# A change to a kernel

A Trainium2 kernel in raw Bass for eight cores. Each change is traced through the code before it is run; then its result is given, and at the end why.

## The inputs

From the reference program:

~~~python
kernel_name = 'mk_xattn_ffn_d2_seqx_r8_2c94a7'
~~~

The reference program's inputs, by name, type and shape, before any split over the cores:

~~~text
x: float32 [32, 128, 128]
ctx_1024: float32 [32, 128, 128]
L0_xattn_Wq: float32 [128, 128]
L0_xattn_bq: float32 [128]
L0_xattn_Wk: float32 [128, 128]
L0_xattn_bk: float32 [128]
L0_xattn_Wv: float32 [128, 128]
L0_xattn_bv: float32 [128]
L0_xattn_Wo: float32 [128, 128]
L0_xattn_bo: float32 [128]
L0_ffn_clip_x: float32 [1]
L0_ffn_clip_down: float32 [1]
L0_ffn_w_gate: float32 [352, 128]
L0_ffn_w_up: float32 [352, 128]
L0_ffn_w_down: float32 [128, 352]
L1_xattn_Wq: float32 [128, 128]
L1_xattn_Wk: float32 [128, 128]
L1_xattn_Wv: float32 [128, 128]
L1_xattn_bv: float32 [128]
L1_xattn_Wo: float32 [128, 128]
L1_xattn_bo: float32 [128]
L1_ffn_gate_w: float32 [16, 128]
L1_ffn_expert_bias: float32 [16]
L1_ffn_w1: float32 [16, 128, 128]
L1_ffn_w2: float32 [16, 128, 128]
L1_ffn_w3: float32 [16, 128, 128]
L1_ffn_sw1: float32 [128, 128]
L1_ffn_sw2: float32 [128, 128]
L1_ffn_sw3: float32 [128, 128]
~~~

## The kernel

This version passes the check below. Parts that the changes do not touch are left out, as marked.

~~~python
from contextlib import ExitStack, contextmanager
import concourse.bass as bass
from concourse import mybir
F32 = mybir.dt.float32
F16 = mybir.dt.float16
BF16 = mybir.dt.bfloat16
ALU = mybir.AluOpType
ACT = mybir.ActivationFunctionType
AX = mybir.AxisListType
P = 128
B = 32
S = 128
D = 128
H = 16
DK = D // H
HG = 4
NG = H // HG
CB = 4
CT = CB * S
# ... lines 20 to 22 left out
OB = B // CORES
NT = B * S
INNER = 352
ROWS = [128, 128, 96]
NI = len(ROWS)
E = 16
TOPK = 4
R = HG * DK
MROW = 3 * R
VW = DK + 1
SCALE = float(DK) ** -0.5
MSCALE = 1024.0
EPS = 1e-5
QMAX = 127.0
# ... lines 37 to 43 stand in the diff
    deepest = max(lag for lag, _ in stages)
    for n in range(count + deepest):
        for lag, stage in stages:
            if 0 <= n - lag < count:
                stage(n - lag, (n - lag) % 2)
def build(nc, x, ctxT, w, consts, outT):
    ds = bass.ds
    with ExitStack() as top:
        def sb(name, shape, dt=F32):
            return top.enter_context(nc.sbuf_tensor(name, shape, dt))
        def sem(name):
            return top.enter_context(nc.semaphore(name))
        X = sb("X", [P, B, D])
# ... lines 57 to 65 left out
        identf = packed[:, 0:P]
# ... lines 67 to 75 left out
        onesf = sb("onesf", [P, P])
        bor = sb("bor", [1, 2, D])
        BVW = sb("BVW", [P, 2, D])
        BO = sb("BO", [P, 2, D])
        HL = sb("HL", [P, 2, 4, CT], F16)
        KD = sb("KD", [P, 2, HG, CT], F16)
        QDW = sb("QDW", [P, 2, NG * HG * CT // 2])
        QD = [QDW[:, u, :].bitcast(F16).rearrange("p (g h t) -> p g h t", g=NG, h=HG) for u in range(2)]
        KPB = sb("KPB", [P, 2, NG, CT], F16)
        KP = [KPB[:, u] for u in range(2)]
        VR = sb("VR", [P, 3, CB, H, VW])
        HOWN = sb("HOWN", [P, NI, CT])
# ... lines 88 to 97 stand in the diff
            nc.vector.tensor_copy(MEAN[:, :], moments[:, b:b + CB, 0])
            nc.vector.tensor_scalar(VAR[:, :], moments[:, b:b + CB, 1], EPS, None, ALU.add).then_inc(step, 1)
            dve.wait_ge(step, 2)
            nc.vector.tensor_tensor(NWS[:, :], RSTD[:, :], RSTD[:, :], ALU.mult).then_inc(step, 1)
            dve.wait_ge(step, 3)
            nc.vector.tensor_tensor(NWS[:, :], NWS[:, :], VAR[:, :], ALU.mult).then_inc(step, 1)
            dve.wait_ge(step, 4)
            nc.vector.tensor_scalar(NWS[:, :], NWS[:, :], -0.5, 1.5, ALU.mult, ALU.add).then_inc(step, 1)
            dve.wait_ge(step, 5)
            nc.vector.tensor_tensor(RSTD[:, :], NWS[:, :], RSTD[:, :], ALU.mult).then_inc(step, 1)
# ... lines 108 to 114 left out
        def k_stores(scratch, u):
            rows = scratch.rearrange("(m n d) t -> m d n t", n=3, d=DK)
            return [(rows[:, :, n, :], HL[:, u, part, :]) for n, part in ((0, k_hi), (2, k_hi), (1, k_lo))]
        def q_stores(scratch, u):
            rows = scratch.rearrange("(m n d) t -> m d n t", n=3, d=DK)
            return [(rows[:, :, n, :], HL[:, u, part, :]) for n, part in ((0, q_hi), (1, q_hi), (2, q_lo))]
# ... lines 121 to 126 left out
        K_PIECE, V_PIECE, XT_PIECE, Q_PIECE = range(4)
# ... lines 128 to 130 left out
        def layer(L):
# ... lines 132 to 136 left out
            if first:
                PIECES = [(4 * c + p - (5 if c else 9), c, p) for c in range(chunks) for p in range(4)]
                PIECES += [(4 * chunks + p - 5, chunks, p) for p in (K_PIECE, V_PIECE)]
            else:
                PIECES = [(-2, 0, XT_PIECE), (-1, 0, Q_PIECE)]
            order = {(c, p): n for n, (_, c, p) in enumerate(PIECES)}
# ... lines 143 to 164 left out
            with ExitStack() as own:
                def osb(name, shape, dt=F32):
                    return own.enter_context(nc.sbuf_tensor(f"{name}{L}", shape, dt))
# ... lines 168 to 176 left out
                if first:
# ... lines 178 to 183 left out
                    spread, last_root = sem("k_spread"), sem("last_root")
# ... lines 185 to 187 left out
                piece_mm, kept, low = (sem(f"{n}_{t}") for n in ("piece_mm", "piece_kept", "low_made"))
                stored_q = [sem(f"q_stored{u}_{t}") for u in range(2)]
                prob_in = [sem(f"probs_operands_loaded{u}_{t}") for u in range(2)]
                s_mm, maxed = sem(f"scores_ready_{t}"), sem(f"maxima_taken_{t}")
                m_turned, m_kept = sem(f"maxima_turned_{t}"), sem(f"maxima_kept_{t}")
                m_in = [sem(f"maxima_row_loaded{u}_{t}") for u in range(2)]
# ... lines 194 to 208 left out
                with nc.Block() as block:
                    @block.sync
                    def _(sp):
                        def load_ctx(c):
                            if c >= 2:
                                sp.wait_ge(piece_mm, order[c - 2, V_PIECE] + 1)
                            col = c % NC
                            sp.dma_start(CX[:, c % 2, :], ctxT[:, col * CT:(col + 1) * CT]).then_inc(cx_in[c % 2], 16)
                        def store(c, piece, stores, done):
                            sp.wait_ge(kept, order[c, piece] + 1)
                            for n, (dst, src) in enumerate(stores):
                                if n == len(stores) - 1:
                                    sp.wait_ge(low, low_order[c, piece] + 1)
                                sp.dma_start(dst, src).then_inc(done, 16)
# ... lines 223 to 226 left out
                        def load_k(c):
                            u = q_slot(c)
                            sp.wait_ge(stored_k[u], 48 * (c // 2 + 1))
                            if c < 2:
                                sp.wait_ge(rows_set[c], 1)
                            else:
                                sp.wait_ge(st_mm, ((c - 1) * CB) * NG)
                            for dst, src in k_loads(k_scratch[u], u):
                                sp.dma_start(dst, src).then_inc(prob_in[u], 16)
                        def load_q(c):
                            u = q_slot(c)
                            sp.wait_ge(stored_q[u], 48 * (c // 2 + 1))
                            if first and c < 2:
                                sp.wait_ge(zeroed[c], 1)
                            elif first:
                                sp.wait_ge(st_mm, ((c - 1) * CB) * NG)
                            for dst, src in q_loads(q_scratch[u], u):
                                sp.dma_start(dst, src).then_inc(prob_in[u], 16)
                        def store_maxima(b):
                            u, tok = q_slot(b // CB), slice(b % CB * S, (b % CB + 1) * S)
                            sp.wait_ge(m_kept, b + 1)
# ... lines 248 to 255 left out
                        for s in range(START, LAST):
# ... lines 257 to 273 left out
                            if first and 0 <= s - 8 < len(ffn_loads):
                                dst, src = ffn_loads[s - 8]
                                sp.dma_start(dst, src).then_inc(ffn_in, 16)
                        if first:
                            load_k(chunks)
                            u = q_slot(chunks)
                            sp.wait_ge(prob_in[u], 16 * (NPROB * (chunks // 2) + 1))
                    @block.gpsimd
                    def _(pool):
                        count = [0]
                        def link(ins):
                            count[0] += 1
                            ins.then_inc(pstep, 1)
                            pool.wait_ge(pstep, count[0])
                        def normalise(which, moments, aggregated, c, out, done):
                            b = slice(c * CB, (c + 1) * CB)
                            full = [P, CB, D]
# ... lines 291 to 301 left out
                            nc.gpsimd.tensor_tensor(out, out, r.unsqueeze(2).to_broadcast(full), ALU.mult).then_inc(done, 1)
                        def normalise_in(c):
                            if c >= 2:
                                pool.wait_ge(piece_mm, order[c - 2, XT_PIECE] + 1)
# ... lines 306 to 309 left out
                        def add_bias(c):
# ... lines 311 to 314 left out
                            nc.gpsimd.tensor_tensor(xs, xs, BO[:, L, :].unsqueeze(1).to_broadcast([P, CB, D]),
                                                    ALU.add).then_inc(biased, 1)
                        def split_weights(n):
# ... lines 318 to 322 left out
                            nc.gpsimd.tensor_tensor(lo, w_raw[:, :], hi, ALU.subtract).then_inc(w_split, 1)
                        def load_weights(n):
# ... lines 325 to 328 left out
                            pool.dma_start(raw[:, 0:E, :], w[a]).then_inc(w_in, 16)
                            pool.dma_start(raw[:, E, :], w[b]).then_inc(w_in, 16)
                        if first:
                            prepare_pool(pool, root)
                            for s in range(START, LAST + 3):
                                if s == -3:
                                    nc.gpsimd.memset(QDW[:, 1, :], 0.0).then_inc(zeroed[1], 1)
# ... lines 336 to 352 left out
                    def _(pe):
                        def piece(c, p):
# ... lines 355 to 357 left out
                            if not first or n >= 4 and (c, p) != (1, V_PIECE):
                                wait(pe, kept, n)
                                wait(pe, low, sum(order[cp] < n for cp in LOWS))
                            if first and (c, p) == (1, V_PIECE):
                                pe.wait_ge(kept, order[0, XT_PIECE] + 1)
# ... lines 363 to 374 left out
                            if p == Q_PIECE:
                                pe.wait_ge(kept, order[c, XT_PIECE] + 1)
# ... lines 377 to 511 left out
                    def _(act):
                        def keep_piece(c, p):
# ... lines 514 to 519 left out
                            if p in (K_PIECE, Q_PIECE):
                                part, bias = (k_hi, 1) if p == K_PIECE else (q_hi, 0)
# ... lines 522 to 539 left out
                        def probs(b, g):
                            act.wait_ge(st_mm, b * NG + g + 1)
                            wait(act, pv, b * NG + g - 3)
                            nc.scalar.activation(PT[:, g, :], bank[2 + g % 2], ACT.Exp, scale=SCALE).then_inc(exped, 1)
                        def keep_maxima(b):
                            act.wait_ge(m_turned, b + 1)
                            wait(act, m_in[b % 2], 16 * (b // 2))
                            nc.scalar.mul(MT[:, b % 2, :], bank[6][0:H, 0:S], -1.0 / MSCALE).then_inc(m_kept, 1)
                        def keep_out_T(b):
                            act.wait_ge(pv, b * NG + NG)
                            wait(act, turned, b - 1)
                            nc.scalar.copy(OT[:, b % 2, :], bank[4]).then_inc(ot_kept, 1)
                        def keep_out_F(b):
                            act.wait_ge(of_turned, b + 1)
                            wait(act, proj, b - 1)
                            nc.scalar.copy(OF[:, b % 2, :], bank[7][:, 0:S]).then_inc(of_kept, 1)
# ... lines 556 to 562 left out
                        for s in range(START, LAST):
# ... lines 564 to 580 left out
                            if first and s == 2:
                                act.wait_ge(biases_mm, 1)
                                nc.scalar.copy(BO[:, :, :], bank[7][:, 0:2 * D]).then_inc(biases_made, 1)
                                act.wait_ge(clips_in, 16 * len(clip_loads))
                                nc.scalar.activation(SIG[:, :], clips[:, :], ACT.Exp, scale=-1.0).then_inc(expd, 1)
# ... lines 586 to 592 left out
                    def _(dve):
                        def stats_in(b):
                            if b % CB == 0:
                                dve.wait_ge(x_in[b // CB], 16)
                            nc.vector.bn_stats(STATS[:, 0, b, :], X[:, b, :]).then_inc(st0, 1)
# ... lines 598 to 600 left out
                        def make_low(c, p):
                            weights = 1 if not first or c == chunks else 0
                            u = q_slot(c)
                            part, bias = (k_hi, 1) if p == K_PIECE else (q_hi, 0)
                            dve.wait_ge(kept, order[c, p] + 1)
                            nc.vector.scalar_tensor_tensor(HL[:, u, part + 1, :], piece_bank(c, p), bqk[:, weights, bias:bias + 1],
                                                           HL[:, u, part, :], ALU.add, ALU.subtract).then_inc(low, 1)
                        def spread_k(c):
                            u = q_slot(c)
                            dve.wait_ge(kept, order[c, K_PIECE] + 1)
# ... lines 611 to 615 left out
                            ins.then_inc(spread, 1)
                        def normalise(b):
# ... lines 618 to 620 left out
                            nc.vector.reciprocal(REC[:, b % 2, :].unsqueeze(2), out[:, :, DK:DK + 1]).then_inc(recd, 1)
                            dve.wait_ge(recd, b + 1)
                            nc.vector.tensor_tensor(OQ[:, b % 2, :].rearrange("p (h d) -> p h d", d=DK), out[:, :, 0:DK],
                                                    REC[:, b % 2, :].unsqueeze(2).to_broadcast([P, H, DK]),
                                                    ALU.mult).then_inc(normed, 1)
                        def maxima(b, half):
# ... lines 627 to 630 left out
                            nc.vector.tensor_reduce(M[:, b % 2, 2 * HG * half:2 * HG * (half + 1)],
                                                    PS[:, at:at + 1024].rearrange("p (h t) -> p h t", t=S),
                                                    AX.X, ALU.max).then_inc(maxed, 1)
                        def residual(b):
# ... lines 635 to 637 left out
                            nc.vector.tensor_tensor(X[:, b, :], bank[7][:, S:S + D], X[:, b, :], ALU.add).then_inc(added, 1)
                        def stats_out(b):
                            dve.wait_ge(added, b + 1)
                            nc.vector.bn_stats(STATS[:, 1, b, :], X[:, b, :]).then_inc(st1, 1)
# ... lines 642 to 748 left out
        def prepare_vector(dve):
# ... lines 750 to 752 left out
            nc.vector.memset(onesf[:, :], 1.0).then_inc(const_made, 1)
# ... lines 754 to 777 left out
        def ffn_weights_vector(dve):
            count = [0]
            def link(ins):
                count[0] += 1
                ins.then_inc(chain, 1)
            def linked():
                dve.wait_ge(chain, count[0])
            def largest():
                dve.wait_ge(ffn_in, 16 * len(ffn_loads))
                dve.wait_ge(padded, 1)
                link(nc.vector.tensor_reduce(SW[:, 0:2 * NI], WR[:, :, :], AX.X, ALU.max, apply_absolute_value=True))
            def largest_down():
                link(nc.vector.tensor_reduce(SW[:, 2 * NI:], WDR[:, :], AX.X, ALU.max, apply_absolute_value=True))
            def scales():
                linked()
                link(nc.vector.tensor_scalar(SW[:, :], SW[:, :], 1.0 / QMAX, None, ALU.mult))
            def inverses():
                linked()
                link(nc.vector.reciprocal(ISW[:, :], SW[:, :]))
            def round_tiles(k):
                def stage():
                    linked()
                    for m in range(k * NI, (k + 1) * NI):
                        rows = WR[0:ROWS[m % NI], m, :]
                        ins = nc.vector.tensor_scalar(rows, rows, ISW[0:ROWS[m % NI], m:m + 1], MAGIC, ALU.mult, ALU.add)
                    link(ins)
                return stage
            def round_down():
                link(nc.vector.tensor_scalar(WDR[:, :], WDR[:, :], ISW[:, 2 * NI:], MAGIC, ALU.mult, ALU.add))
            def clip_tiles():
                linked()
                nc.vector.tensor_scalar(WR[:, :, :], WR[:, :, :], MAGIC, QMAX, ALU.subtract, ALU.min).then_inc(quantised, 1)
            def clip_down():
# ... lines 811 to 826 stand in the diff
            def sigmoid():
# ... lines 828 to 834 stand in the diff
                for i, rows in enumerate(ROWS):
                    nc.tensor.transpose(bank[k][:, P * i:P * i + rows], WR[0:rows, NI * k + i, :], identf[0:rows, 0:rows])
            for i, rows in enumerate(ROWS):
                out = bank[i][:, INNER:INNER + D] if i < NI - 1 else bank[5][0:rows, 0:D]
                nc.tensor.transpose(out, WDR[:, P * i:P * i + rows], identf)
            pe.wait_ge(sd_made, 1)
            nc.tensor.matmul(bank[5][:, D:2 * D], onesf[:, :], sd_diag[:, :], start=True, stop=True).then_inc(w_turned, 1)
        def ffn_weights_act(act):
            act.wait_ge(w_turned, 1)
            for k in range(2):
                nc.scalar.copy(WGT[:, k, :], bank[k][:, 0:INNER])
                nc.scalar.copy(WDT[:, k, :], bank[k][:, INNER:INNER + D])
            nc.scalar.copy(WDT[0:ROWS[-1], NI - 1, :], bank[5][0:ROWS[-1], 0:D])
            nc.scalar.copy(SDB[:, :], bank[5][:, D:2 * D])
        def ffn():
            LAST_TILE = NI - 1
            TURN, MUL = 1, 2
            RING = 4
            up_bank = bank[2:2 + RING]
            with ExitStack() as own:
                def osb(name, shape, dt=F32):
                    return own.enter_context(nc.sbuf_tensor(name, shape, dt))
                QX = osb("QX", [P, 2, CB, D])
                XQ = osb("XQ", [P, 2, CT], BF16)
                SL = osb("SL", [P, RING, CT])
# ... lines 860 to 871 left out
                gate_mm, up_mm, silu = sem("gate_mm"), sem("up_mm"), sem("silu_done")
                hid, hid_last, up_kept = sem("hidden_made"), sem("hidden_last_made"), sem("up_last_kept")
                maxed = sem("hidden_maxed")
                h_rounded, h_clipped, h_ints = sem("h_rounded"), sem("h_clipped"), sem("h_integers")
                h_last, down, step = sem("h_last_integers"), sem("down_mm"), sem("ffn_step")
                def hidden_of(n):
                    return HOWN[:, :, :] if n < OWN else HS[:, n % 2]
                def product_done(eng, m):
                    if m >= 0:
# ... lines 881 to 883 left out
                        else:
                            eng.wait_ge(hid, n * LAST_TILE + i + 1)
# ... lines 886 to 895 left out
                with nc.Block() as block:
                    @block.vector
                    def _(dve):
                        count = [0]
                        def link(ins):
                            count[0] += 1
                            ins.then_inc(step, 1)
                            dve.wait_ge(step, count[0])
# ... lines 904 to 911 left out
                        def product(n, i):
                            m = n * NI + i
                            dve.wait_ge(up_mm, m + 1)
                            dve.wait_ge(silu, m + 1)
                            nc.vector.tensor_tensor(hidden_of(n)[:, i, :], up_bank[m % RING], SL[:, m % RING, :],
                                                    ALU.mult).then_inc(hid, 1)
                        def maxima(n):
                            dve.wait_ge(hid, (n + 1) * LAST_TILE)
# ... lines 920 to 926 left out
                        nc.vector.tensor_reduce(AMX[:, 0, 0:1], CMX[:, :], AX.X, ALU.max).then_inc(x_max, 1)
# ... lines 928 to 931 left out
                        nc.vector.tensor_scalar(SWX[:, :], SW[:, 0:2 * NI], SACT[:, 0:1], None, ALU.mult).then_inc(x_scale, 1)
# ... lines 933 to 945 left out
                        nc.vector.tensor_reduce(AMX[:, 1, 0:1], CMS[:, :], AX.X, ALU.max).then_inc(h_max, 1)
# ... lines 947 to 955 left out
                        nc.vector.tensor_scalar(HQ[0:rows, LAST_TILE, :], last, MAGIC, None, ALU.subtract).then_inc(h_last, 1)
# ... lines 957 to 960 left out
                        dve.wait_ge(down, 1)
# ... lines 962 to 973 left out
                    def _(pool):
                        def clip(n):
                            if n:
                                pool.wait_ge(rounded, n + 1)
                                nc.gpsimd.tensor_scalar(QX[:, n % 2], QX[:, n % 2], MAGIC + QMAX, MAGIC - QMAX - 1.0,
                                                        ALU.min, ALU.max).then_inc(quant, 1)
                        def product(n):
                            m = n * NI + LAST_TILE
                            pool.wait_ge(up_kept, n + 1)
                            if n >= OWN + 2:
                                pool.wait_ge(maxed, n - 1)
                            rows = ROWS[LAST_TILE]
                            nc.gpsimd.tensor_tensor(hidden_of(n)[0:rows, LAST_TILE, :], UL[0:rows, n % 2, :],
                                                    SL[0:rows, m % RING, :], ALU.mult).then_inc(hid_last, 1)
                        chunks_staged([(0, clip), (MUL, product)])
                    @block.tensor
                    def _(pe):
                        def whole_amax(which, part, whole):
                            pe.wait_ge(part, 1)
                            nc.tensor.transpose(amax_bank[0:1, 0:P], AMX[:, which, 0:1], identf).then_inc(amax_row, 1)
# ... lines 994 to 1006 left out
                        def gate_up(*which):
                            def stage(n):
                                for i in which:
                                    m, rows = n * NI + i, ROWS[i]
                                    if i == 0:
                                        pe.wait_ge(xq, n + 1)
                                    if m >= 2:
                                        pe.wait_ge(silu, m - 1)
                                    nc.tensor.matmul(bank[m % 2][0:rows, :], WGT[:, 0, P * i:P * i + rows], XQ[:, n % 2, :],
                                                     start=True, stop=True).then_inc(gate_mm, 1)
                                    up_read(pe, m - RING)
                                    nc.tensor.matmul(up_bank[m % RING][0:rows, :], WGT[:, 1, P * i:P * i + rows],
                                                     XQ[:, n % 2, :], start=True, stop=True).then_inc(up_mm, 1)
                            return stage
# ... lines 1021 to 1025 left out
                        pe.wait_ge(silu, NC * NI)
# ... lines 1027 to 1036 left out
                        ins.then_inc(down, 1)
                        warm(WARM_DOWN)
                    @block.scalar
                    def _(act):
                        def round_input(n):
                            if n >= 2:
                                act.wait_ge(turned, n - 1)
                            xn = XOWN[:, :, :] if n < OWN else X[:, n * CB:(n + 1) * CB, :]
                            nc.scalar.activation(QX[:, n % 2], xn, ACT.Copy, bias=MAGIC, scale=INV[:, 0:1]).then_inc(rounded, 1)
                        def integers(n):
                            act.wait_ge(turned, n + 1)
                            if n >= 2:
                                act.wait_ge(up_mm, (n - 1) * NI)
                            nc.scalar.activation(XQ[:, n % 2, :], bank[6 + n % 2], ACT.Copy, bias=-MAGIC).then_inc(xq, 1)
                        def gate_silu(*which):
                            def stage(n):
                                for i in which:
                                    m, rows = n * NI + i, ROWS[i]
                                    act.wait_ge(gate_mm, m + 1)
                                    product_done(act, m - RING)
                                    nc.scalar.activation(SL[0:rows, m % RING, :], bank[m % 2][0:rows, :], ACT.Silu,
                                                         scale=SWX[0:rows, i:i + 1]).then_inc(silu, 1)
                                    if i == LAST_TILE:
                                        act.wait_ge(up_mm, m + 1)
                                        product_done(act, m - 2 * NI)
                                        nc.scalar.copy(UL[0:rows, n % 2, :], up_bank[m % RING][0:rows, :]).then_inc(up_kept, 1)
                            return stage
                        nc.scalar.activation(RS[:, 0:1], onesf[:, 0:1], ACT.Silu)
                        act.wait_ge(x_scale, 1)
                        chunks_staged([(0, round_input), (MUL, gate_silu(0, 1)), (TURN, integers), (MUL, gate_silu(2))])
                        act.wait_ge(h_scale, 1)
                        for i in range(LAST_TILE):
                            nc.scalar.activation(HOWN[:, i, :], HOWN[:, i, :], ACT.Copy, bias=MAGIC,
                                                 scale=RS[:, i:i + 1]).then_inc(h_rounded, 1)
                        for i in range(LAST_TILE):
                            act.wait_ge(h_clipped, i + 1)
                            nc.scalar.activation(HQ[:, i, :], HOWN[:, i, :], ACT.Copy, bias=-MAGIC).then_inc(h_ints, 1)
        W1, W3, W2 = ([part[:, n * n_w:(n + 1) * n_w].rearrange("p (e i) -> p e i", i=D) for part in (w_hi, w_lo)]
                      for n in range(3))
        def moe():
            TOK = OB * S
# ... lines 1078 to 1085 stand in the diff
                def osb(name, shape, dt=F32):
                    return own.enter_context(nc.sbuf_tensor(name, shape, dt))
                XN = osb("XNR", [P, OB, D])
                XT = osb("XTR", [P, TOK])
                XH, XL = osb("XHR", [P, TOK], F16), osb("XLR", [P, TOK], F16)
                T8 = osb("T8", [P, OB, 8])
# ... lines 1092 to 1115 stand in the diff
                    else:
                        eng.wait_ge(hid_lo_last, j + 1 - POOL_LOWS)
# ... lines 1118 to 1123 stand in the diff
                            nc.tensor.matmul(out, weights[0][:, e, :], hi, start=first, stop=False, skip_group_check=True)
                            nc.tensor.matmul(out, weights[0][:, e, :], lo, start=False, stop=False, skip_group_check=True)
# ... lines 1126 to 1181 stand in the diff
                            down_mm(j)
                    @block.scalar
# ... lines 1184 to 1210 stand in the diff
                            make_hi(j)
                        act.wait_ge(down, EN)
                        nc.scalar.copy(YT[:, :], ybank[:, :]).then_inc(yk, 1)
                        act.wait_ge(yk, 1)
                        act.dma_start(outT, YT[:, :]).then_inc(stored, 16)
                        act.wait_ge(stored, 16)
                    @block.gpsimd
                    def _(pool):
                        own_power(pool, root)
                        for j in range(POOL_LOWS):
                            pool.wait_ge(hid_hi, j + 1)
                            if j >= SLOTS:
                                pool.wait_ge(down, j - SLOTS + 1)
                            make_low(nc.gpsimd, j).then_inc(hid_lo, 1)
                    @block.vector
                    def _(dve):
                        count = [0]
                        def link(ins):
                            count[0] += 1
                            ins.then_inc(chain, 1)
                            dve.wait_ge(chain, count[0])
                        def make_product(j):
                            dve.wait_ge(up_mm, j + 1)
# ... lines 1234 to 1240 stand in the diff
                            if j >= SLOTS:
                                low_made(dve, j - SLOTS)
# ... lines 1243 to 1251 stand in the diff
                        for b in range(OB):
                            nc.vector.tensor_scalar(XN[:, b, :], X[:, b, :], MEAN[:, b:b + 1], RSTD[:, b:b + 1],
                                                    ALU.subtract, ALU.mult).then_inc(xn, 1)
# ... lines 1255 to 1263 stand in the diff
                        link(nc.vector.memset(T8[:, :, TOPK:], -BIG))
                        for b in range(OB):
                            ins = nc.vector.match_replace(CUT[:, b, :], T8[:, b, :], BI[:, b, :], BIG)
                        link(ins)
                        link(nc.vector.tensor_tensor(ABOVE[:, :, :], CUT[:, :, 0:E], BI[:, :, 0:E], ALU.is_equal))
                        link(nc.vector.scalar_tensor_tensor(SC[:, :, :], ABOVE[:, :, :], -BIG, RAW[:, :, :],
                                                            ALU.mult, ALU.add))
                        link(nc.vector.tensor_reduce(CNT[:, :], SC[:, :, :], AX.X, ALU.max))
                        nc.vector.tensor_tensor(SC[:, :, :], SC[:, :, :], CNT[:, :].unsqueeze(2).to_broadcast(full),
                                                ALU.subtract).then_inc(ex, 1)
                        make_product(0)
# ... lines 1275 to 1288 stand in the diff
                                make_product(j + AHEAD)
                        for j in range(POOL_LOWS, EN):
                            dve.wait_ge(hid_hi, j + 1)
                            dve.wait_ge(down, j - SLOTS + 1)
# ... lines 1293 to 1298 stand in the diff
        moe()
def kernel(**inputs):
    import ml_dtypes
    import numpy as np
    import concourse.bacc as bacc
    from concourse.bass_utils import run_bass_kernel_spmd
    a = {k: np.asarray(v) for k, v in inputs.items()}
    i = np.arange(S)
    hidden = i[:, None] <= i[None, :]
# ... lines 1308 to 1315 left out
    shared = {
# ... lines 1317 to 1319 left out
        "clip_x": a["L0_ffn_clip_x"], "clip_down": a["L0_ffn_clip_down"],
# ... lines 1321 to 1328 left out
    for core in range(CORES):
# ... lines 1330 to 1343 left out
~~~

## The check

Each version is built for the chip and then run in the instruction-level simulator with its race detector on. The run must end, and the outputs must be finite and agree with the reference within bounds. A version can fail by a data race, a semaphore race, a deadlock, NaN or inf, wrong values, a read of memory that it has not written, or a refusal by the build. The simulator fills memory that was never written with NaN and refuses most reads of bytes that still belong to an earlier tile. The race detector takes semaphore waits and drains, with what follows from them, as order. Queue order serves between TensorE's matmuls and transposes, except in the row-tile case below; on another engine it does not order a compute instruction's write after an earlier compute instruction's read, whatever the distance. It also counts as data races, when nothing orders them, two engines on one PSUM bank and 32-partition quadrant, reads included; two matmuls from different row tiles of one tiling mode into one bank and quadrant; and two Pool instructions in which different Q7 cores both read or both write the same 16 partitions, the cores being counted from each operand's start partition. A wait on an engine's compute instruction covers its earlier compute instructions. Most reads of SBUF or PSUM bytes last written under another tensor's name are refused, padding included.

## Change 1, to the kernel above

~~~diff
--- before.py
+++ after.py
@@ -37,7 +37,6 @@
 PACKED = P + 8 * D + 6 + HG
 MAGIC = 12582912.0
 BIG = 1e30
-LOSCALE = 2048.0
 def span(n, size):
     return slice(n * size, (n + 1) * size) if isinstance(n, int) else bass.ds(n * size, size)
 def pipeline(stages, count):
@@ -88,10 +87,8 @@
         EXPERTS = E + 1
         n_w = EXPERTS * D
         w_hi, w_lo = (sb(f"experts_{part}", [P, 3 * n_w], F16) for part in ("hi", "lo"))
-        SEL = sb("SEL", [2 * E, E, P], F16)
         GW = sb("GW", [P, E])
         EB = sb("EB", [P, E])
-        sel_col = sb("sel_col", [2 * E, E])
         PS = top.enter_context(nc.psum_tensor("PS", [P, 8 * 512], F32))
         bank = [PS[:, n * 512:(n + 1) * 512] for n in range(8)]
         def chunk_root(dve, moments, b, step):
@@ -811,16 +808,6 @@
                 nc.vector.tensor_scalar(WDR[:, :], WDR[:, :], MAGIC, QMAX, ALU.subtract, ALU.min).then_inc(quantised, 1)
             def diagonal():
                 nc.vector.tensor_scalar(sd_diag[:, :], identf, SW[:, 2 * NI:], None, ALU.mult).then_inc(sd_made, 1)
-            def select_columns():
-                link(nc.vector.scalar_tensor_tensor(sel_col[:, :], identf[0:2 * E, E:2 * E], 1.0 / LOSCALE,
-                                                    identf[0:2 * E, 0:E], ALU.mult, ALU.add))
-            def select(part):
-                def stage():
-                    if part == 0:
-                        linked()
-                    e = slice(part * E // 2, (part + 1) * E // 2)
-                    nc.vector.tensor_copy(SEL[:, e, :], sel_col[:, e].unsqueeze(2).to_broadcast([2 * E, E // 2, P]))
-                return stage
             def sigmoid_sum():
                 dve.wait_ge(expd, 1)
                 link(nc.vector.tensor_scalar(SIG[:, :], SIG[:, :], 1.0, None, ALU.add))
@@ -828,7 +815,7 @@
                 linked()
                 link(nc.vector.reciprocal(SIG[:, :], SIG[:, :]))
             return [largest, largest_down, scales, inverses, round_tiles(0), round_tiles(1), round_down, clip_tiles,
-                    clip_down, diagonal, select_columns, select(0), select(1), sigmoid_sum, sigmoid]
+                    clip_down, diagonal, sigmoid_sum, sigmoid]
         def ffn_weights_tensor(pe):
             pe.wait_ge(quantised, 2)
             for k in range(2):
@@ -1078,8 +1065,11 @@
             EN = E + 1
             SHARED = E
             order = [SHARED] + list(range(E))
-            AHEAD = 3
+            AHEAD = 8
             RING = AHEAD + 2
+            BEFORE_GATES = 5
+            GATE_LOADS = ((0, 1), (1, 4), (4, 8), (8, 12), (12, 16))
+            BANKS = 3
             SLOTS = 4
             POOL_LOWS = EN - 2
             with ExitStack() as own:
@@ -1092,24 +1082,27 @@
                 RAW, ABOVE, EQ, SC = (osb(n, [P, OB, E]) for n in ("RAW", "ABOVE", "EQ", "SC"))
                 BI, CUT = osb("BI", [P, OB, E + TOPK]), osb("CUT", [P, OB, E + TOPK])
                 CNT = osb("CNT", [P, OB])
-                GH = osb("GH", [P, OB, E], F16)
-                GP = osb("GP", [P, OB, 2 * E])
-                GT = osb("GT", [2 * E, TOK], F16)
-                SL = osb("SLE", [P, 2, TOK])
+                GT = osb("GT", [E, TOK])
+                GB = QDW[:, :, :].rearrange("p u (e t) -> p (u e) t", t=TOK)
+                SL = osb("SLE", [P, BANKS, TOK])
                 HU = osb("HU", [P, RING, TOK])
                 HE = osb("HE", [P, SLOTS, TOK])
                 HH, HL = (osb(n, [P, SLOTS, TOK], F16) for n in ("HH", "HLE"))
                 YT = osb("YT", [P, TOK])
                 xn, turned, x_kept, x_hi, x_lo = (sem(f"m_{n}") for n in ("normed", "turned", "xt_kept", "x_hi", "x_lo"))
                 logits, chain, ex = sem("m_logits"), sem("router_chain"), sem("router_exp")
+                logits_kept = sem("m_logits_kept")
                 gates, g_turned, g_kept = sem("gates"), sem("gates_turned"), sem("gates_kept")
-                gate_mm, up_mm, spread, down = sem("e_gate_mm"), sem("e_up_mm"), sem("gates_spread"), sem("e_down_mm")
+                gate_mm, up_mm, down = sem("e_gate_mm"), sem("e_up_mm"), sem("e_down_mm")
+                gates_out = sem("gates_stored")
+                gates_in = [sem(f"gates_loaded{n}") for n in range(len(GATE_LOADS))]
                 silu, product, hid = sem("e_silu"), sem("e_product"), sem("e_hidden")
                 hid_hi, hid_lo, hid_lo_last = sem("e_hidden_hi"), sem("e_hidden_lo"), sem("e_hidden_lo_last")
                 yk, stored = sem("y_kept"), sem("out_stored")
                 root = sem("own_root_moe")
                 full = [P, OB, E]
-                ybank, gbanks, rbank = bank[4], (bank[5], bank[6]), bank[7]
+                gate_bank, up_bank = (bank[0], bank[1], bank[5]), (bank[2], bank[3], bank[6])
+                ybank, rbank = bank[4], bank[7]
                 def low_made(eng, j):
                     if j < POOL_LOWS:
                         eng.wait_ge(hid_lo, j + 1)
@@ -1118,6 +1111,13 @@
                 def make_low(engine, j):
                     return engine.tensor_tensor(HL[:, j % SLOTS, :], HE[:, j % SLOTS, :], HH[:, j % SLOTS, :], ALU.subtract)
                 with nc.Block() as block:
+                    @block.sync
+                    def _(sp):
+                        sp.wait_ge(g_kept, 1)
+                        sp.dma_start(gate_scratch, GT[:, :]).then_inc(gates_out, 16)
+                        sp.wait_ge(gates_out, 16)
+                        for n, (a, b) in enumerate(GATE_LOADS):
+                            sp.dma_start(GB[:, a:b, :], gate_scratch[a:b].partition_broadcast(P)).then_inc(gates_in[n], 16)
                     @block.tensor
                     def _(pe):
                         def split_product(out, weights, e, hi, lo, first, last):
@@ -1126,56 +1126,44 @@
                             return nc.tensor.matmul(out, weights[1][:, e, :], hi, start=False, stop=last,
                                                     skip_group_check=True)
                         def gate_up(j):
-                            k, e = j % 2, order[j]
-                            if j >= 2:
-                                pe.wait_ge(silu, j - 1)
-                            split_product(bank[k][:, :], W1, e, XH[:, :], XL[:, :], True, True).then_inc(gate_mm, 1)
-                            if j >= 2:
-                                pe.wait_ge(product, j - 1)
-                            split_product(bank[2 + k][:, :], W3, e, XH[:, :], XL[:, :], True, True).then_inc(up_mm, 1)
-                        def spread_gates(j):
-                            e = order[j]
-                            if e == SHARED:
-                                return
-                            if j == 1:
-                                pe.wait_ge(g_kept, 1)
-                            if j >= 3:
-                                pe.wait_ge(hid, j - 1)
-                            nc.tensor.matmul(gbanks[j % 2][:, :], SEL[:, e, :], GT[:, :],
-                                             start=True, stop=True).then_inc(spread, 1)
+                            k, e = j % BANKS, order[j]
+                            if j >= BANKS:
+                                pe.wait_ge(silu, j - BANKS + 1)
+                            split_product(gate_bank[k], W1, e, XH[:, :], XL[:, :], True, True).then_inc(gate_mm, 1)
+                            if j >= BANKS:
+                                pe.wait_ge(product, j - BANKS + 1)
+                            split_product(up_bank[k], W3, e, XH[:, :], XL[:, :], True, True).then_inc(up_mm, 1)
                         def down_mm(j):
                             k = j % SLOTS
                             low_made(pe, j)
-                            ins = split_product(ybank[:, :], W2, order[j], HH[:, k, :], HL[:, k, :], j == 0, j == EN - 1)
-                            ins.then_inc(down, 1)
-                            if j == 0:
-                                for b in range(OB):
-                                    nc.tensor.matmul(ybank[:, b * S:(b + 1) * S], X[:, b, :], identf, start=False,
-                                                     stop=False, skip_group_check=True)
+                            split_product(ybank, W2, order[j], HH[:, k, :], HL[:, k, :], False, j == EN - 1).then_inc(down, 1)
                         warm(WARM_MOE)
+                        for b in range(OB):
+                            nc.tensor.matmul(ybank[:, b * S:(b + 1) * S], X[:, b, :], identf, start=b == 0,
+                                             stop=False, skip_group_check=True)
                         for b in range(OB):
                             pe.wait_ge(xn, b + 1)
                             ins = nc.tensor.transpose(rbank[:, b * S:(b + 1) * S], XN[:, b, :], identf)
                         ins.then_inc(turned, 1)
+                        pe.wait_ge(x_lo, 1)
+                        gate_up(0)
                         pe.wait_ge(x_kept, 1)
                         for b in range(OB):
-                            ins = nc.tensor.matmul(gbanks[0][:, b * E:(b + 1) * E], XT[:, b * S:(b + 1) * S], GW[:, :],
+                            ins = nc.tensor.matmul(gate_bank[1][:, b * E:(b + 1) * E], XT[:, b * S:(b + 1) * S], GW[:, :],
                                                    start=True, stop=True)
                         ins.then_inc(logits, 1)
-                        pe.wait_ge(x_lo, 1)
-                        for j in range(AHEAD):
+                        pe.wait_ge(logits_kept, 2)
+                        for j in range(1, BEFORE_GATES):
                             gate_up(j)
                         pe.wait_ge(gates, 1)
                         for b in range(OB):
-                            ins = nc.tensor.transpose(rbank[0:2 * E, b * S:(b + 1) * S], GP[:, b, :], identf)
+                            ins = nc.tensor.transpose(rbank[0:E, b * S:(b + 1) * S], EQ[:, b, :], identf)
                         ins.then_inc(g_turned, 1)
+                        for j in range(BEFORE_GATES, AHEAD):
+                            gate_up(j)
                         for j in range(EN):
                             if j + AHEAD < EN:
                                 gate_up(j + AHEAD)
-                            if j < EN - 1:
-                                spread_gates(j)
-                            if j == EN - 2:
-                                spread_gates(EN - 1)
                             if j >= 2:
                                 down_mm(j - 2)
                         for j in (EN - 2, EN - 1):
@@ -1184,27 +1172,29 @@
                     def _(act):
                         def make_silu(j):
                             act.wait_ge(gate_mm, j + 1)
-                            if j >= 2:
-                                act.wait_ge(product, j - 1)
-                            nc.scalar.activation(SL[:, j % 2, :], bank[j % 2][:, :], ACT.Silu).then_inc(silu, 1)
+                            if j >= BANKS:
+                                act.wait_ge(product, j - BANKS + 1)
+                            nc.scalar.activation(SL[:, j % BANKS, :], gate_bank[j % BANKS], ACT.Silu).then_inc(silu, 1)
                         def make_hi(j):
                             act.wait_ge(hid, j + 1)
                             if j >= SLOTS:
                                 act.wait_ge(down, j - SLOTS + 1)
                             nc.scalar.copy(HH[:, j % SLOTS, :], HE[:, j % SLOTS, :]).then_inc(hid_hi, 1)
+                        nc.scalar.activation(YT[:, 0:1], onesf[:, 0:1], ACT.Silu)
                         act.wait_ge(turned, 1)
+                        nc.scalar.copy(XH[:, :], rbank[:, :]).then_inc(x_hi, 1)
+                        act.wait_ge(x_lo, 1)
                         nc.scalar.copy(XT[:, :], rbank[:, :]).then_inc(x_kept, 1)
-                        act.wait_ge(x_kept, 1)
-                        nc.scalar.copy(XH[:, :], rbank[:, :]).then_inc(x_hi, 1)
-                        nc.scalar.activation(YT[:, 0:1], XT[:, 0:1], ACT.Silu)
                         make_silu(0)
-                        nc.scalar.activation(YT[:, 1:2], XT[:, 0:1], ACT.Exp)
+                        nc.scalar.activation(YT[:, 1:2], onesf[:, 0:1], ACT.Exp)
                         act.wait_ge(ex, 1)
                         nc.scalar.activation(EQ[:, :, :], SC[:, :, :], ACT.Exp).then_inc(ex, 1)
-                        make_silu(1)
-                        make_silu(2)
+                        for j in range(1, BEFORE_GATES):
+                            make_silu(j)
                         act.wait_ge(g_turned, 1)
-                        nc.scalar.copy(GT[:, :], rbank[0:2 * E, :]).then_inc(g_kept, 1)
+                        nc.scalar.copy(GT[:, :], rbank[0:E, :]).then_inc(g_kept, 1)
+                        for j in range(BEFORE_GATES, AHEAD):
+                            make_silu(j)
                         for j in range(EN):
                             if j + AHEAD < EN:
                                 make_silu(j + AHEAD)
@@ -1234,7 +1224,7 @@
                             dve.wait_ge(silu, j + 1)
                             if j >= RING:
                                 dve.wait_ge(hid, j - RING + 1)
-                            nc.vector.tensor_tensor(HU[:, j % RING, :], bank[2 + j % 2][:, :], SL[:, j % 2, :],
+                            nc.vector.tensor_tensor(HU[:, j % RING, :], up_bank[j % BANKS], SL[:, j % BANKS, :],
                                                     ALU.mult).then_inc(product, 1)
                         def gate(j):
                             dve.wait_ge(product, j + 1)
@@ -1243,9 +1233,10 @@
                             if order[j] == SHARED:
                                 ins = nc.vector.tensor_copy(HE[:, j % SLOTS, :], HU[:, j % RING, :])
                             else:
-                                dve.wait_ge(spread, j)
+                                e = order[j]
+                                dve.wait_ge(gates_in[sum(b <= e for _, b in GATE_LOADS)], 16)
                                 ins = nc.vector.tensor_tensor(HE[:, j % SLOTS, :], HU[:, j % RING, :],
-                                                              gbanks[j % 2][:, :], ALU.mult)
+                                                              GB[:, e, :], ALU.mult)
                             ins.then_inc(hid, 1)
                         nc.vector.memset(BI[:, :, E:], -BIG)
                         chunk_root(dve, MV1, 0, root)
@@ -1255,9 +1246,10 @@
                         dve.wait_ge(x_hi, 1)
                         nc.vector.tensor_tensor(XL[:, :], rbank[:, :], XH[:, :], ALU.subtract).then_inc(x_lo, 1)
                         dve.wait_ge(logits, 1)
-                        nc.vector.tensor_copy(RAW[:, :, :], gbanks[0][:, 0:OB * E])
-                        link(nc.vector.tensor_tensor(BI[:, :, 0:E], gbanks[0][:, 0:OB * E].rearrange("p (b e) -> p b e", b=OB),
-                                                     EB[:, :].unsqueeze(1).to_broadcast(full), ALU.add))
+                        nc.vector.tensor_copy(RAW[:, :, :], gate_bank[1][:, 0:OB * E]).then_inc(logits_kept, 1)
+                        nc.vector.tensor_tensor(BI[:, :, 0:E], gate_bank[1][:, 0:OB * E].rearrange("p (b e) -> p b e", b=OB),
+                                                EB[:, :].unsqueeze(1).to_broadcast(full), ALU.add).then_inc(logits_kept, 1)
+                        dve.wait_ge(logits_kept, 2)
                         for b in range(OB):
                             ins = nc.vector.max(T8[:, b, :], BI[:, b, 0:E])
                         link(ins)
@@ -1275,14 +1267,10 @@
                         dve.wait_ge(ex, 2)
                         link(nc.vector.tensor_reduce(CNT[:, :], EQ[:, :, :], AX.X, ALU.add))
                         link(nc.vector.reciprocal(CNT[:, :], CNT[:, :]))
-                        link(nc.vector.tensor_tensor(EQ[:, :, :], EQ[:, :, :], CNT[:, :].unsqueeze(2).to_broadcast(full),
-                                                     ALU.mult))
-                        link(nc.vector.tensor_copy(GH[:, :, :], EQ[:, :, :]))
-                        nc.vector.tensor_copy(GP[:, :, 0:E], GH[:, :, :])
-                        link(nc.vector.tensor_tensor(GP[:, :, E:], EQ[:, :, :], GH[:, :, :], ALU.subtract))
-                        nc.vector.tensor_scalar(GP[:, :, E:], GP[:, :, E:], LOSCALE, None, ALU.mult).then_inc(gates, 1)
-                        make_product(1)
-                        make_product(2)
+                        nc.vector.tensor_tensor(EQ[:, :, :], EQ[:, :, :], CNT[:, :].unsqueeze(2).to_broadcast(full),
+                                                ALU.mult).then_inc(gates, 1)
+                        for j in range(1, AHEAD):
+                            make_product(j)
                         for j in range(EN):
                             gate(j)
                             if j + AHEAD < EN:
@@ -1293,6 +1281,7 @@
                             make_low(nc.vector, j).then_inc(hid_lo_last, 1)
         k_scratch, q_scratch = ([nc.dram_tensor(f"{n}_scratch{u}", [3 * D, CT], F16, kind="Internal").ap()
                                  for u in range(2)] for n in "kq")
+        gate_scratch = nc.dram_tensor("gate_scratch", [E, OB * S], F32, kind="Internal").ap()
         layer(0)
         ffn()
         layer(1)
~~~

### Trace

1. Hunks in diff order.
 - `LOSCALE`, `SEL`, `sel_col` and the stages `select_columns`, `select(0)`, `select(1)` go.
 - `AHEAD` 3→8, so `RING` 5→10; `BEFORE_GATES`, `GATE_LOADS` and `BANKS = 3` are new.
 - `GH`, `GP` go; `GT` becomes F32 [16, 512]; `GB` views `QDW`; `SL` has 3 slots.
 - Semaphores: `logits_kept`, `gates_out`, five `gates_in` are new; `spread` goes. Gate banks become 0, 1, 5, up banks 2, 3, 6; 4 and 7 keep their roles.
 - A sync block carries the gates through `gate_scratch` in DRAM.
 - TensorE: three-bank `gate_up`, residual first into `ybank`, logits in bank 1, transposes of `EQ`.
 - ScalarE: `XH` before `XT`, new order of silus. VectorE: `up_bank`, `GB`, shorter gate tail.

2. Removed stages. The list falls from 15 to 13. `sigmoid` still calls `linked()` after the `link` of `sigmoid_sum`, and `sigmoid_sum` waits on `expd` itself. The removed `linked()` served `sel_col` alone. The consumer of the list is left out. Nothing printed still reads `SEL` or `GP`.

3. Is `GB` shaped and owned correctly? `QDW` has 4·4·512/2 = 4096 words for each u. With t = 512, e = 8 and `(u e)` = 16, u's stride 4096 = 8·512 merges evenly. The loads write it under `QDW`'s own name before any read. Layer 1's use of `QDW` lies in earlier blocks, before `ffn()` or `moe()` starts its block. `gate_scratch` is bound before `moe()` is called, so the closure finds it.

4. The DRAM trip. ScalarE copies `rbank[0:E, :]` to `GT` and raises `g_kept`; SP waits for 1, stores [16, 512], waits `gates_out` ≥ 16, then loads. The Trainium skill's DMA page says a reading DMA must be issued only after the writer's full completion count; that wait is present. Each load has its own semaphore and waits for 16, so counts cannot mix. Indices: e=0 gives 0, e=1 and 3 give 1, e=4 gives 2, e=15 gives 4, each the piece that holds e. Source `[b-a, 512]` broadcast over 128 partitions matches `GB[:, a:b, :]`; a repeated source is allowed.

5. `rbank` order among engines. Transposes raise `turned`; ScalarE reads for `XH` and raises `x_hi`; VectorE waits, reads for `XL`, raises `x_lo`; ScalarE waits `x_lo` and reads for `XT`. Two readers never overlap on bank 7. TensorE waits `x_lo` and `x_kept` before it transposes `EQ` there, so every earlier read is covered. `gate_up(0)` needs `XH` and `XL`, and `x_lo` implies both.

6. Can bank 1 collide between logits and `gate_up(1)`? Logits go to `gate_bank[1]`, and VectorE reads them twice, each read raising `logits_kept`. TensorE waits for 2 before `gate_up(1)`. ScalarE touches bank 1 only after `gate_mm` ≥ 2. VectorE waits 2 before `max`, which covers `RAW`, `BI` and the earlier memset of `BI`'s tail. Closed.

7. Does the residual accumulate rightly? In `ybank`, b=0 has `start=True`, b=1..3 write other columns with `start=False`. The PSUM page of the Trainium skill says the first clears the bits of the whole bank, and a later flagless matmul overwrites where the bit is clear. So columns 128 to 511 are overwritten, and every down product then adds. No later `start=True` lands in bank 4: `split_product(..., False, ...)`.

8. Three-bank rotation. `gate_up(3)` rewrites bank 0 after `silu` ≥ 1 and bank 2 after `product` ≥ 1. `gate_up(16)`, k=1, waits both ≥ 14, meaning j=13 was read. `make_silu(3)` rewrites `SL` slot 0 after `product` ≥ 1. `HU`: `make_product(10)` waits `hid` ≥ 1, so `gate(0)` has read slot 0; `make_product(16)` waits `hid` ≥ 7, j=6. All exact.

9. Does the start deadlock? `gate_up(3)` needs product 1, which VectorE issues before waiting `ex` ≥ 2. `gate_up(4)` needs product 2, which VectorE issues only after raising `gates`. VectorE's path to `gates` needs ScalarE's second `ex`, which comes after `make_silu(0)` and before `make_silu(1)`. Neither needs `gate_up(4)`. Then `make_product(1)` needs `up_mm` 2 and `silu` 2, both reachable. TensorE finishes j=4, waits `gates` and transposes. ScalarE's silus 1 to 4 need gate matmuls 2 to 5 and at most product 2, then it takes `g_turned`. j=5 needs silu 3 and product 3; j=7 needs 5 and 5, with silu 4 done before `g_kept`. No cycle.

10. Steady state and end. TensorE trip 0 issues `gate_up(8)`, needing silu 6 and product 6, both in the pre-loop runs. VectorE `gate(0)` has no load to wait for; `gate(1)` waits `gates_in[0]`. Trip 8: `gate(8)` waits low 4; Pool's low 4 needs `hid_hi` 5 and `down` 1; `down_mm(0)` sits in TensorE trip 2, whose `gate_up(10)` needs product 8, a pre-loop product. ScalarE's `make_hi(4)` needs `down` 1 as well and follows `make_silu(12)`, whose product 10 comes from VectorE trip 1. The tail: VectorE's lows 15 and 16 wait `down` 12 and 13; TensorE issues `down_mm(13)` in trip 15 and only afterwards needs low 15. Closed.

11. The gate chain. `EQ` is scaled in place after a linked reciprocal, then raises `gates`; TensorE transposes [128, 16] to [16, 128] four times, filling `rbank[0:16]`. `GT` is F32, so the `LOSCALE` split is not needed. VectorE's `gate` now reads two SBUF inputs, `HU` and `GB`, both from partition 0. Operands are legal. The warm-up activations read `onesf`, filled by a VectorE memset under its own name, and write `YT`, rewritten whole at the end by ScalarE.

12. Space. In `moe`: `HU` +10240, `SL` +2048, `GT` +1024, `GP` −512, `GH` −128; top level −4096 and −64. Net is +8512 bytes per partition. The expert tensors printed come to about 55 KB, and the printed top-level ones to about 122 KB; the remaining tensors are left out, so the total cannot be formed. The 208 KiB limit appears to leave room.

13. Weighing. The riskiest new access is VectorE's read of `GB` from a reused buffer through DRAM, closed by `sp.wait_ge(gates_out, 16)` and the separate `gates_in` waits. Bank 1's double use is closed by `pe.wait_ge(logits_kept, 2)`. No fault was found; left-out stage scheduling and space remain small risks. A pass is expected.

Verdict before the run: it passes the check (chance of passing: 86 in 100).

### Result

The version passed the check. It also gave the right result on a Trainium2 chip.

## Why change 1 passed

A near version failed with a data race:

~~~text
PsumBankConflict: PSUM bank conflict (core 0): DVE READ(PS) and the earlier Activation READ(PS) both use PSUM bank 7, partitions 0-31, and nothing orders them: the earlier instruction is Activation instruction #358 and engine DVE is only synchronized with Activation instructions through #357.
Prior Instruction I-5354 : ACT TensorCopy out=[dt.float32@XTR_set:[[512, 128], [1, 512]]] in=[dt.float32@PS_set+3584:[[4096, 128], [1, 512]]]  update:S[m_xt_kept]++1
[cut]
~~~

From that version to this one:

~~~diff
--- before.py
+++ after.py
@@ -1140,5 +1140,5 @@
                         warm(WARM_MOE)
                         for b in range(OB):
-                            nc.tensor.matmul(ybank[:, b * S:(b + 1) * S], X[:, b, :], identf, start=True,
+                            nc.tensor.matmul(ybank[:, b * S:(b + 1) * S], X[:, b, :], identf, start=b == 0,
                                              stop=False, skip_group_check=True)
                         for b in range(OB):
@@ -1184,4 +1184,5 @@
                         act.wait_ge(turned, 1)
                         nc.scalar.copy(XH[:, :], rbank[:, :]).then_inc(x_hi, 1)
+                        act.wait_ge(x_lo, 1)
                         nc.scalar.copy(XT[:, :], rbank[:, :]).then_inc(x_kept, 1)
                         make_silu(0)
~~~

The change reorders the reads of `rbank`, PSUM bank 7. ScalarE copies it to `XH` and raises `x_hi`. VectorE waits for `x_hi` and reads the same bank for `XL`. ScalarE then reads it again for `XT`. Two readers on one bank and quadrant conflict: the check's rules count reads, and the Trainium skill's PSUM page measured `PSUM_COLLISION` for a ScalarE read beside a VectorE read.

`act.wait_ge(x_lo, 1)` before the `XT` copy keeps them apart, because `x_lo` is raised by VectorE's own read. The kernel before the change was ordered the other way: both ScalarE reads came first, and `x_hi` was raised by the second, so VectorE's wait covered both.

The near version has the new order without that wait. Its message names Activation instruction #358, the copy to `XTR`, as unordered with a VectorE read, which is synchronized only through #357. The XH copy stands directly before the XT copy there, so #357 is that copy, whose `x_hi` VectorE waits for, and the DVE read is the `XL` subtract, VectorE's only read of bank 7 in `moe`.

The near version also has `start=True` on all four residual matmuls. The message does not concern that line. By the PSUM page each start would clear the whole bank's bits, so the first down product would overwrite columns 0 to 383 of the residual; not run separately.

The trace in hindsight. The forecast was right. Step 5 decided it: it follows `x_hi`, VectorE's read, `x_lo` and ScalarE's second read, and finds that the readers of bank 7 never overlap. Step 7 closes the other differing line, with one start for bank 4.

Step 12's net of +8512 bytes recounts correctly: 10240 + 2048 + 1024 − 512 − 128 − 4096 − 64. Its "about 122 KB" is somewhat high: the top-level tensors whose shapes are printed come to 116,608 bytes per partition. Step 2 is false in "from 15 to 13": three stages go, so 12 remain. Step 3 is false in placing layer 1 before `ffn()`: the calls run `layer(0)`, `ffn()`, `layer(1)`, and only the order before `moe()` holds, which is the one that matters for `GB`. None of these slips touches the verdict. Step 2 rested on the left-out consumer of the stage list, and step 12 on unprinted tensors. The pass settles both doubts: the build found space, and the shorter list caused no fault.

To carry over. When a change swaps the order of two reads of one PSUM bank around a semaphore that another engine waits on, check that the read moved after the increment is ordered with that engine's own access to the bank, reads included.
